# A change to a kernel

A Trainium2 kernel in raw Bass. Each change is traced through the code before it is run; then its result is given, and at the end why.

## The inputs

From the reference program:

~~~python
kernel_name = 'mk_perceiver_d1_seqx_r2_f9faf3'
~~~

The reference program's inputs, by name, type and shape:

~~~text
x: float32 [16, 64, 512]
ctx_1024: float32 [16, 512, 512]
L0_xattn_Wq: float32 [512, 1024]
L0_xattn_bq: float32 [1024]
L0_xattn_Wk: float32 [512, 1024]
L0_xattn_bk: float32 [1024]
L0_xattn_Wv: float32 [512, 1024]
L0_xattn_bv: float32 [1024]
L0_xattn_Wo: float32 [1024, 512]
L0_xattn_bo: float32 [512]
L0_xattn_ln_gamma: float32 [512]
L0_xattn_ln_beta: float32 [512]
L0_attn_Wq: float32 [512, 512]
L0_attn_bq: float32 [512]
L0_attn_Wk: float32 [512, 512]
L0_attn_bk: float32 [512]
L0_attn_Wv: float32 [512, 512]
L0_attn_bv: float32 [512]
L0_attn_Wo: float32 [512, 512]
L0_attn_bo: float32 [512]
L0_ffn_W1: float32 [8, 512, 2048]
L0_ffn_b1: float32 [8, 2048]
L0_ffn_W2: float32 [8, 2048, 512]
L0_ffn_b2: float32 [8, 512]
L0_ffn_Wr: float32 [512, 8]
L0_ffn_br: float32 [8]
~~~

## The kernel

This version passes the check below. Parts that the changes do not touch are left out, as marked.

~~~python
from contextlib import ExitStack
import numpy as np
import concourse.bass as bass
from concourse import mybir
F32 = mybir.dt.float32
F32R = mybir.dt.float32r
BF16 = mybir.dt.bfloat16
U32 = mybir.dt.uint32
I32 = mybir.dt.int32
ALU = mybir.AluOpType
ACT = mybir.ActivationFunctionType
AX = mybir.AxisListType.X
KB = 1024
P = 128
def perceiver_block(nc, a, out):
    B, TB, D = 16, 64, 512
    T = B * TB
    NT = T // P
    KD = D // P
    NKEY = 512
    H1, HD1 = 16, 64
    HV = H1 * HD1
    NJ = HV // P
# ... lines 24 to 30 left out
    with ExitStack() as stack:
# ... lines 32 to 63 left out
        before = small("before", [P, P], BF16)
# ... lines 65 to 80 left out
        ctx = [[place(f"ctx{r}{i}", kb + 8 * i, [P, KD, NKEY], F32R) for i in range(2)] for r, kb in enumerate((c0 + 64, o + 16))]
# ... lines 82 to 93 left out
        x1_rows = nc.dram_tensor("x1_rows", (T, D), F32).ap()
        x1 = place("x1", c0 + 32, [P, NT, D])
# ... lines 96 to 137 left out
        def sem(name):
            return stack.enter_context(nc.semaphore(name))
# ... lines 140 to 145 left out
        NS = B * NJ
        HALF = NJ // 2
        x_in = a["x"].rearrange("(t p) d -> p t d", p=P)
        wo_in = a["Wo"].rearrange("(j p) n -> p j n", p=P)
# ... lines 150 to 170 stand in the diff
        raw_of += [(n + L_E) % 3 for n in range(10)] + [n % 4 for n in range(2 * E * NI - 10)]
        raw_turn = [raw_of[:n].count(r) for n, r in enumerate(raw_of)]
        def ctx_load(b, c):
            return L_CTX0 + c if b == 0 else number["ctx", b, c]
        def wo_load(k):
            return number["wo", k]
        def wa_load(t):
            return number["wa", t]
        def w_load(q, i):
            return L_E + q * NI + i
        mhalf_set, ident_in, columns_in = sem("mhalf_set"), sem("ident_in"), sem("columns_in")
        x_loaded = [sem(f"x_loaded{h}") for h in range(4)]
        raw_loaded = [sem(f"raw_loaded{r}") for r in range(4)]
        split_hi = sem("split_hi")
        split_done = [sem(f"split_done{r}") for r in range(4)]
        x_stats, x_pow, x_normal, bq_scaled = sem("x_stats"), sem("x_pow"), sem("x_normal"), sem("bq_scaled")
        xnT_psum, xnT_hi, xnT_lo = sem("xnT_psum"), sem("xnT_hi"), sem("xnT_lo")
        q_psum, q_done, bv_in, qbd_zero = sem("q_psum"), sem("q_done"), sem("bv_in"), sem("qbd_zero")
        k_psum, k_hi, k_lo, v_psum, v_done = (sem(n) for n in ("k_psum", "k_hi", "k_lo", "v_psum", "v_done"))
        qbd_hi, qbd_lo = sem("qbd_hi"), sem("qbd_lo")
        s_psum, s_max, s_exp, s_recip, p_done = (sem(n) for n in ("s_psum", "s_max", "s_exp", "s_recip", "p_done"))
# ... lines 192 to 198 stand in the diff
        bias_in, r_in = [sem(f"bias_in{v}") for v in range(4)], sem("r_in")
        qkv_psum, qk_done, rope_sin, rope_cos, rope_done = (sem(n) for n in ("qkv_psum", "qk_done", "rope_sin", "rope_cos", "rope_done"))
        v2_done = sem("v2_done")
        qkT_psum, qT2_done, kT2_done = sem("qkT_psum"), sem("qT2_done"), sem("kT2_done")
        s2_psum, s2_max, s2_exp, s2_recip, p2_done = (sem(n) for n in ("s2_psum", "s2_max", "s2_exp", "s2_recip", "p2_done"))
        p2T_psum, p2T_done, o2_psum, o2_hi, o2_lo = (sem(n) for n in ("p2T_psum", "p2T_done", "o2_psum", "o2_hi", "o2_lo"))
        x1_bias, d_psum, x2_done, x2_stat, x2_pow = (sem(n) for n in ("x1_bias", "d_psum", "x2_done", "x2_stat", "x2_pow"))
        e_norm, x2T_psum, x2T_done, lg_psum = (sem(n) for n in ("e_norm", "x2T_psum", "x2T_done", "lg_psum"))
        route_step, route_exp, seen, rank_psum, slot_step = (sem(n) for n in ("route_step", "route_exp", "seen", "rank_psum", "slot_step"))
        rows_sent = [sem(f"rows_sent{r}") for r in range(3)]
        first_sent = sem("first_sent")
        out_seeded = sem("out_seeded")
        spares_in, e_in, count_psum, count_done = sem("spares_in"), sem("e_in"), sem("count_psum"), sem("count_done")
        rows_in = [sem(f"rows_in{c}") for c in range(CH)]
        meta_in, b2_in = ([sem(f"{n}{r}") for r in range(2)] for n in ("meta_in", "b2_in"))
        ys_bias = sem("ys_bias")
        xgT_psum, xgT_hi, xgT_lo = sem("xgT_psum"), sem("xgT_hi"), sem("xgT_lo")
        h_psum, gelu_done, h_hi, h_lo = sem("h_psum"), sem("gelu_done"), sem("h_hi"), sem("h_lo")
        y_psum, y_ready, y_done, out_added, scattered = (sem(n) for n in ("y_psum", "y_ready", "y_done", "out_added", "scattered"))
        out_wide = [sem(f"out_wide{q}") for q in range(2 * E)]
        LAG = 3
        def turned_at(i):
            return {8: 0, 10: 1, 12: 2, 14: 3}.get(i)
# ... lines 222 to 227 left out
        def sync_program(sp):
            def fetch(n, src):
                r = raw_of[n]
                dst = raw[r][:] if len(src.shape) == 2 else raw[r][:].rearrange("p (a b) -> p a b", a=src.shape[1])
                if raw_turn[n]:
                    sp.wait_ge(split_done[r], raw_turn[n])
                sp.dma_start(dst, src).then_inc(raw_loaded[r], 16)
            sp.dma_start(ident[:], a["ident"]).then_inc(ident_in, 16)
            def load_x(h):
                sp.dma_start(xs[:, 2 * h:2 * h + 2, :], x_in[:, 2 * h:2 * h + 2, :]).then_inc(x_loaded[h], 16)
            def fetch_q(k):
                fetch(L_WQ + k, a["Wq"][k * P:(k + 1) * P, :])
# ... lines 240 to 244 left out
            for dst, name in ((bqc, "bq"), (bkc, "bk"), (b1c, "b1"), (cosb, "cos"), (sinb, "sin")):
# ... lines 246 to 255 stand in the diff
            sp.wait_ge(q_psum, 2 * NJ)
            sp.dma_start(bvb[:], a["bv"].partition_broadcast(P)).then_inc(bv_in, 16)
            sp.dma_start(gab[:], a["gamma"].partition_broadcast(P)).then_inc(c_vectors_in, 16)
            def fetch_wo(k):
                i = k % 4
                fetch(wo_load(k), wo_in[:, 2 * i:2 * i + 2, :])
            def fetch_attention(t):
                w, c = divmod(t, 2)
                src = a[("aWq", "aWk", "aWv", "aWo")[w]].rearrange("(k p) n -> p k n", p=P)
                fetch(wa_load(t), src[:, 2 * c:2 * c + 2, :])
            def first_residual(t):
                if t:
                    sp.wait_ge(x1_done, t)
                sp.dma_start(ya[:], residuals[0, t * P:(t + 1) * P]).then_inc(ya_in, 16)
            def second_residual(t):
                if t:
                    sp.wait_ge(nxT_psum, t)
                sp.dma_start(xc[:], residuals[1, t * P:(t + 1) * P]).then_inc(xc_in, 16)
            for n in range(NS):
                b, j = divmod(n, NJ)
                if n == 1:
# ... lines 277 to 284 stand in the diff
                    sp.wait_ge(residual_added, 32)
                    first_residual(0)
                    second_residual(0)
                elif n > 18 and n % 16 == 2:
                    first_residual(n // 16 - 1)
                elif n > 24 and n % 16 == 7:
                    second_residual(n // 16 - 1)
# ... lines 292 to 323 stand in the diff
                fetch(w_load(0, i), w12[0, i])
            for t in range(NT - 1):
                store_seed(sp, t)
            fetch(w_load(0, 3), w12[0, 3])
            store_seed(sp, NT - 1)
            for i in range(4, NI):
                if i == 13:
                    sp.wait_ge(out_seeded, SEEDS)
                    sp.wait_ge(e_norm, NT)
                fetch(w_load(0, i), w12[0, i])
            for q in range(1, E):
                for i in range(NI):
                    fetch(w_load(q, i), w12[q, i])
            sp.wait_ge(count_done, 2)
            most = sp.value_load(count[0:1, E:E + 1], min_val=0, max_val=T)
            with sp.If(most > WIDE):
                for q in range(E, 2 * E):
                    for i in range(NI):
                        fetch(w_load(q, i), w12[q - E, i])
            sp.wait_ge(out_added, 32 * E)
            sp.wait_ge(out_wide[E - 1], 32)
        def store_seed(sp, t):
            sp.wait_ge(x2_done, t + 1)
            sp.dma_start(out[t * P:(t + 1) * P, :], x1[:, t, :]).then_inc(out_seeded, 16)
            if t < CH:
                sp.dma_start(out[T + t * P:T + (t + 1) * P, :], x1[:, t, :]).then_inc(out_seeded, 16)
        SEEDS = 16 * (NT + CH)
        def tensor_program(pe):
# ... lines 352 to 404 left out
            def project_v(n):
                u, kt = divmod(n, HALF)
                b, g = divmod(u, 2)
                cs = slice(g * 512, g * 512 + 512)
                ks = slice(kt * P, (kt + 1) * P)
                if n == 0:
                    loaded(*range(L_WV, L_WV + 4))
                if n >= 2:
                    pe.wait_ge(v_done, n - 1)
                products(bank[2 + n % 2], split_pairs([pair(ctx[b % 2], slice(None), k, ks) for k in range(KD)],
                                                      [pair(Wv, slice(None), k, cs) for k in range(KD)])).then_inc(v_psum, 1)
            def project_k(n):
                b, j = divmod(n, NJ)
# ... lines 418 to 420 left out
                if j == 0:
                    loaded(ctx_load(b, 0), ctx_load(b, 1))
                if n >= 2:
                    pe.wait_ge(k_lo, 2 * n - 2)
                products(bank[n % 2], split_pairs([pair(Wk, slice(None), k, js) for k in range(KD)],
                                                  [pair(ctx[b % 2], slice(None), k) for k in range(KD)])).then_inc(k_psum, 1)
            def scores(n):
                v, j = divmod(n, HALF)
# ... lines 429 to 434 left out
                else:
                    pe.wait_ge(q_done, 2 * NJ)
# ... lines 437 to 444 left out
            def weigh(u):
                pe.wait_ge(pT_done, HALF * (u + 1))
                pe.wait_ge(v_done, HALF * (u + 1))
                if u:
                    pe.wait_ge(o_lo, u)
                if u >= 4:
                    pe.wait_ge(c_sum, u - 3)
                if u >= 8:
                    pe.wait_ge(nxT_lo, u // 4 - 1)
                for s in range(HALF):
# ... lines 455 to 461 left out
            def c_product(k):
                t, i = divmod(k, 4)
# ... lines 464 to 480 stand in the diff
                pe.wait_ge(nxT_lo, t + 1)
                if t == 0:
                    loaded(wa_load(2 * w), wa_load(2 * w + 1))
                    if w < 2:
                        pe.wait_ge(k_lo, 2 * NS)
                    else:
                        pe.wait_ge(v_done, NS)
                elif w == 0:
                    pe.wait_ge(qk_done, 2 * t - 1)
                    if t >= 2:
                        pe.wait_ge(o2_lo, t - 1)
                elif w == 1:
                    pe.wait_ge(qk_done, 2 * t)
                    if t >= 2:
                        pe.wait_ge(x2_done, t - 1)
                else:
                    pe.wait_ge(v2_done, t)
                products(bank[w], split_pairs([(nxall[:, k, rows], nxall[:, KD + k, rows]) for k in range(KD)],
                                              [pair(Wa[w], slice(None), k) for k in range(KD)])).then_inc(qkv_psum, 1)
# ... lines 500 to 517 left out
            for n in range(NS + 3):
                if n < NS:
# ... lines 520 to 528 stand in the diff
                if n >= 20 and n % 4 == 0:
                    c_product((n - 20) // 4)
                if n >= 37 and n % 16 == 5:
# ... lines 532 to 537 stand in the diff
                    loaded(wa_load(6), wa_load(7))
                products(bank[1], split_pairs([pair(o2, slice(None), g) for g in range(4)],
                                              [pair(Wa[3], slice(None), g) for g in range(4)])).then_inc(d_psum, 1)
            def turn_x2(t):
# ... lines 542 to 550 stand in the diff
                if t == 0:
# ... lines 552 to 578 left out
            def d_weigh(t):
# ... lines 580 to 591 left out
                                           PT2[h // 2][keys, at:at + TB], start=True, stop=True)
# ... lines 593 to 632 stand in the diff
                mm = pe.matmul(bank[7][:, 272:272 + E], ones[:], m[:, NT - 1, :], start=n == 0, stop=n == 1)
            mm.then_inc(count_psum, 1)
            def turn_rows(q, c):
# ... lines 636 to 638 left out
                elif c < 2:
# ... lines 640 to 643 left out
            def up(q, i, width):
# ... lines 645 to 650 left out
                elif n == 0:
# ... lines 652 to 673 left out
            def last_downs(q, width):
                chunks = -(-width // P)
                for c in range(chunks):
                    for i in range(NI - LAG, NI):
# ... lines 678 to 686 left out
                        elif c == chunks - 1:
# ... lines 688 to 729 left out
        def vector_program(v):
            def split_lo(n, lo, hi):
                r = raw_of[n]
                src = raw[r][:] if len(lo.shape) == 2 else raw[r][:].rearrange("p (a b) -> p a b", a=lo.shape[1])
                v.wait_ge(split_hi, n + 1)
                v.tensor_tensor(lo, src, hi, ALU.subtract).then_inc(split_done[r], 1)
# ... lines 736 to 774 left out
            v.wait_ge(q_psum, 2 * NJ)
# ... lines 776 to 780 left out
            def build_qbd(u):
                b, half = divmod(u, 2)
                for h in range(2):
# ... lines 784 to 786 left out
                    v.tensor_tensor(q[own, :, other], QO[own, HALF * half:HALF * (half + 1), b * TB:(b + 1) * TB], q[own, :, own], ALU.subtract
                                    ).then_inc(qbd_lo, 1)
            def evict_v(n):
                u, kt = divmod(n, HALF)
                cs = slice((u % 2) * 512, (u % 2) * 512 + 512)
                v.wait_ge(v_psum, n + 1)
                if n == 0:
                    v.wait_ge(bv_in, 16)
                if u >= 2 and kt == 0:
                    v.wait_ge(o_psum, HALF * (u - 1))
                v.tensor_tensor(V[u % 2][:, kt, :], bank[2 + n % 2], bvb[:, cs], ALU.add).then_inc(v_done, 1)
            def o_low(u):
                b, half = divmod(u, 2)
                hi = Ohi[:, HALF * half:HALF * (half + 1), b * TB:(b + 1) * TB]
                v.wait_ge(o_hi, u + 1)
                t, place_of = b // 2, slice(b % 2 * TB, (b % 2 + 1) * TB)
                if t == 0:
                    v.wait_ge(split_done[2], raw_of[:L_E].count(2))
                if 2 * t + half >= 3:
                    v.wait_ge(c_psum, 4 * (t - 1) + 2 * half)
                v.tensor_tensor(Olo[(2 * t + half) % 3][:, :, place_of], bank[7][:, 0:HALF * TB].rearrange("p (s q) -> p s q", s=HALF), hi, ALU.subtract
                                ).then_inc(o_lo, 1)
# ... lines 809 to 816 left out
            def c_add(k):
                t, i = divmod(k, 4)
                v.wait_ge(c_psum, k + 1)
                if i == 0:
                    v.wait_ge(ya_in, 16 * (t + 1))
                else:
                    v.wait_ge(c_sum, k)
                v.tensor_tensor(ya[:], bank[7], ya[:], ALU.add).then_inc(c_sum, 1)
                if i == 3:
                    row_stats(ya[:], 2, ya_stat, t, (c_sum, k + 1))
            def c_scale(t):
                v.wait_ge(ya_pow, t + 1)
                if t == 0:
                    v.wait_ge(c_vectors_in, 16)
                v.scalar_tensor_tensor(ya[:], ya[:], mv2[:, 2, 0:1], gab[:], ALU.subtract, ALU.mult).then_inc(c_norm, 1)
                v.wait_ge(c_norm, t + 1)
                v.wait_ge(xc_in, 16 * (t + 1))
                v.scalar_tensor_tensor(xc[:], ya[:], rstd2[:, 2, 0:1], xc[:], ALU.mult, ALU.add).then_inc(x1_done, 1)
                row_stats(xc[:], 3, x1_stat, t, (x1_done, t + 1))
            def c_shift(t):
                v.wait_ge(x1_pow, t + 1)
                v.scalar_tensor_tensor(rstd2[:, 3, 1:2], mv2[:, 3, 0:1], -1.0, rstd2[:, 3, 0:1], ALU.mult, ALU.mult).then_inc(x1_shift, 1)
            def nxT_low(t):
                src, rows = bank[7].rearrange("p (k q) -> p k q", k=KD), slice(t * P, (t + 1) * P)
                v.wait_ge(nxT_hi, t + 1)
# ... lines 842 to 848 stand in the diff
                        own, other = slice(64 * h, 64 * h + 64), slice(64 - 64 * h, 128 - 64 * h)
# ... lines 850 to 853 left out
                if 1 <= n <= NS:
                    m, r = n - 1, (n - 1) % 3
                    for h in range(2):
                        rows = slice(64 * h, 64 * h + 64)
                        v.wait_ge(s_exp, 3 * m + h + 1)
# ... lines 859 to 866 stand in the diff
                    v.wait_ge(s_recip, m + 1)
                    v.tensor_scalar(Pr[m % 2][:], Pr[m % 2][:], srec[:, r:r + 1], None, ALU.mult).then_inc(p_done, 1)
                if n % HALF == 2 and n // HALF + 1 < NS // HALF:
                    build_qbd(n // HALF + 1)
                if n >= 6 and n % HALF == 2:
                    o_low(n // HALF - 1)
                if n >= 20 and n % 4 == 0:
                    c_add((n - 20) // 4)
                if n >= 33 and n % 16 == 1:
                    c_scale(n // 16 - 2)
                if n >= 34 and n % 16 == 2:
                    c_shift(n // 16 - 2)
                if n >= 37 and n % 16 == 5:
                    nxT_low(n // 16 - 2)
# ... lines 881 to 945 left out
            def list_rows(t):
# ... lines 947 to 949 left out
                if t:
                    v.wait_ge(slot_step, first)
                v.tensor_tensor(place_of, bank[7][:, 256:256 + E], slot_from[:], ALU.add).then_inc(slot_step, 1)
                v.wait_ge(slot_step, first + 1)
                v.tensor_tensor(place_of, place_of, maskb[:, t, :], ALU.mult).then_inc(slot_step, 1)
                v.wait_ge(slot_step, first + 2)
                v.tensor_scalar(slot[:, t, :], place_of, NOWHERE, None, ALU.add).then_inc(slot_step, 1)
# ... lines 957 to 959 left out
            def d_out(t):
# ... lines 961 to 963 left out
                v.tensor_tensor(x1[:, t, :], bank[1], x1[:, t, :], ALU.add).then_inc(x2_done, 1)
# ... lines 965 to 967 left out
                v.bn_stats(bst[:, ring, :], x1[:, t, :]).then_inc(x2_stat, 1)
# ... lines 969 to 972 left out
            def norm_x2(t):
# ... lines 974 to 978 left out
                v.tensor_scalar(nx2[t % 3][:, 0:D], x1[:, t, :], mv2[:, ring, 0:1], rstd2[:, ring, 0:1], ALU.subtract, ALU.mult).then_inc(e_norm, 1)
# ... lines 980 to 984 left out
            def split_low(q, i):
                split_lo(w_load(q, i), Wh[i][1][:], Wh[i][0][:])
# ... lines 987 to 992 stand in the diff
                    d_bias(i, 0)
                if d_on(i, 1):
# ... lines 995 to 1020 stand in the diff
                        v.wait_ge(bias_in[2], 16)
                    if i >= 2:
# ... lines 1023 to 1035 stand in the diff
                    split_low(0, 0)
# ... lines 1037 to 1042 stand in the diff
                    list_rows(i - 2)
            v.tensor_copy(count[:, 0:E], bank[7][:, 272:272 + E]).then_inc(count_done, 1)
# ... lines 1045 to 1050 left out
            def weighted(q):
                for c in range(CH):
                    if q == E - 1:
                        v.wait_ge(y_ready, q + c + 1)
                    elif c == 0:
# ... lines 1056 to 1060 left out
            def job(q, more):
                for i in range(NI):
# ... lines 1063 to 1075 left out
                    if more and turned_at(i) is not None:
# ... lines 1077 to 1096 left out
        def scalar_program(s):
            def split_high(n, hi):
                r = raw_of[n]
                src = raw[r][:] if len(hi.shape) == 2 else raw[r][:].rearrange("p (a b) -> p a b", a=hi.shape[1])
                s.wait_ge(raw_loaded[r], 16 * (raw_turn[n] + 1))
                s.activation(hi, src, ACT.Copy).then_inc(split_hi, 1)
# ... lines 1103 to 1106 left out
                    s.activation(xs[:, t, :], xs[:, t, :], ACT.Identity, bias=nmr[:, t:t + 1], scale=rstd[:, t:t + 1]).then_inc(x_normal, 1)
            def xnT_high(t):
# ... lines 1109 to 1117 stand in the diff
            xnT_high(1)
            normal(1)
            for k in range(1, KD):
                split_high(L_WQ + k, Wq[0][:, k, :])
# ... lines 1122 to 1125 left out
            for half in range(2):
                for j in range(NJ):
# ... lines 1128 to 1130 left out
                    n = half * NJ + j
                    s.wait_ge(q_psum, n + 1)
                    if n == 0:
                        s.wait_ge(bq_scaled, 1)
# ... lines 1135 to 1141 stand in the diff
                        split_high(L_WV + n - 5, Wv[0][:, n - 5, :])
            def build_qbd(u):
                b, half = divmod(u, 2)
                if u >= 2:
                    s.wait_ge(s_psum, HALF * (u - 1))
                for h in range(2):
                    own, other = slice(64 * h, 64 * h + 64), slice(64 - 64 * h, 128 - 64 * h)
                    for dst in (own, other):
                        s.activation(qs[h][u % 2][dst, :, own], QO[own, HALF * half:HALF * (half + 1), b * TB:(b + 1) * TB], ACT.Copy).then_inc(qbd_hi, 1)
            def wo_high(k):
                if k:
                    s.wait_ge(c_psum, k)
                split_high(wo_load(k), Wo[0][:])
            def wa_high(t):
                w, c = divmod(t, 2)
                if t == 0:
                    s.wait_ge(v_psum, NS - NJ)
                elif t == 2:
                    s.wait_ge(k_psum, NS)
                elif t == 6:
                    s.wait_ge(o_psum, NS)
                    s.wait_ge(v_done, NS)
                split_high(wa_load(t), Wa[w][0][:, 2 * c:2 * c + 2, :])
            def nx_normal(t):
                s.wait_ge(x1_shift, t + 1)
                s.wait_ge(x1_out, 16 * (t + 1))
                s.activation(xc[:], xc[:], ACT.Identity, bias=rstd2[:, 3, 1:2], scale=rstd2[:, 3, 0:1]).then_inc(nx_done, 1)
            def nxT_high(t):
                s.wait_ge(nxT_psum, t + 1)
                s.activation(nxall[:, 0:KD, t * P:(t + 1) * P], bank[7].rearrange("p (k q) -> p k q", k=KD), ACT.Copy).then_inc(nxT_hi, 1)
            def o_high(u):
                b, half = divmod(u, 2)
                s.wait_ge(o_psum, HALF * (u + 1))
                s.activation(Ohi[:, HALF * half:HALF * (half + 1), b * TB:(b + 1) * TB], bank[7][:, 0:HALF * TB].rearrange("p (s q) -> p s q", s=HALF),
                             ACT.Copy).then_inc(o_hi, 1)
            s.wait_ge(q_done, 2 * NJ)
            s.wait_ge(qbd_zero, 4)
            build_qbd(0)
            for n in range(NS + 3):
                b, j = divmod(n, NJ)
# ... lines 1182 to 1191 stand in the diff
                    for h in range(2):
                        own = slice(64 * h, 64 * h + 64)
                        s.activation(kT[n % 2][h][own, :], bank[n % 2][own, :], ACT.Identity, bias=bkc[own, j:j + 1]).then_inc(k_hi, 1)
                if 0 <= n - 1 < NS:
# ... lines 1196 to 1198 left out
                        s.wait_ge(pT_psum, m - 1)
# ... lines 1200 to 1205 stand in the diff
                    build_qbd(n // HALF + 1)
                if n >= 6 and n % HALF == 2 and n < NS + 2:
                    o_high(n // HALF - 1)
                if 0 <= n - 2 < NS:
                    m = n - 2
                    s.wait_ge(pT_psum, m + 1)
# ... lines 1212 to 1225 stand in the diff
                if n >= 36 and n % 16 == 4:
                    nx_normal(n // 16 - 2)
                if n >= 37 and n % 16 == 5:
                    nxT_high(n // 16 - 2)
            o_high(NS // HALF - 1)
            def slot_left(i):
                if i < 6:
                    s.wait_ge(qkv_psum, 3 * (NT - 1) + i // 2 + 1)
                elif i < 8:
                    s.wait_ge(nxT_psum, NT)
                elif i == 8:
                    s.wait_ge(x1_bias, NT)
                    s.wait_ge(v2_done, NT)
                elif i == 9:
# ... lines 1240 to 1242 left out
                elif i == 10:
                    s.wait_ge(s2_psum, 2 * NT)
                    s.wait_ge(o2_psum, NT)
                elif i < 13:
                    s.wait_ge(d_psum, NT)
                elif i == 13:
# ... lines 1249 to 1251 left out
                elif i == 14:
# ... lines 1253 to 1259 left out
            def split_first(i):
                slot_left(i)
                split_high(w_load(0, i), Wh[i][0][:])
# ... lines 1263 to 1272 left out
            def turned_p(t, pair_of):
                s.wait_ge(p2T_psum, 2 * t + pair_of + 1)
                if t:
                    s.wait_ge(o2_psum, t)
# ... lines 1277 to 1302 stand in the diff
                    if t:
# ... lines 1304 to 1327 left out
            def rows_high(q, c):
# ... lines 1329 to 1331 left out
                elif c == 0:
# ... lines 1333 to 1335 left out
            def split_next(q, i):
                s.wait_ge(y_psum, NI * (q - 1) + i + 1)
                split_high(w_load(q, i), Wh[i][0][:])
# ... lines 1339 to 1347 left out
            def job(q, more):
                for i in range(NI):
# ... lines 1350 to 1364 left out
                    if more and turned_at(i) is not None:
# ... lines 1366 to 1384 left out
        def gpsimd_program(g):
            def split_lo(n, lo, hi):
                r = raw_of[n]
                src = raw[r][:] if len(lo.shape) == 2 else raw[r][:].rearrange("p (a b) -> p a b", a=lo.shape[1])
                g.wait_ge(split_hi, n + 1)
                g.tensor_tensor(lo, src, hi, ALU.subtract).then_inc(split_done[r], 1)
# ... lines 1391 to 1399 stand in the diff
                power(rstd[:, 2 * h:2 * h + 2], x_pow, x_stats, 6 * h + 5)
            for k in (1, 2):
                split_lo(L_WQ + k, Wq[1][:, k, :], Wq[0][:, k, :])
            for h in range(2, 4):
# ... lines 1404 to 1410 stand in the diff
            def vector_added(i, name, copied):
# ... lines 1412 to 1414 left out
            def wo_low(k):
                split_lo(wo_load(k), Wo[1][:], Wo[0][:])
            def wa_low(t):
                w, c = divmod(t, 2)
                split_lo(wa_load(t), Wa[w][1][:, 2 * c:2 * c + 2, :], Wa[w][0][:, 2 * c:2 * c + 2, :])
# ... lines 1420 to 1423 left out
            def x1_store(t):
# ... lines 1425 to 1432 stand in the diff
                if wo_split_at(n):
                    wo_low((n - 18) // 4)
# ... lines 1435 to 1445 left out
            wa_low(4)
# ... lines 1447 to 1456 stand in the diff
            def send_rows(t, experts):
                if experts.start == 0:
                    g.wait_ge(slot_step, 3 * t + 3)
# ... lines 1460 to 1462 left out
                    send_row(t, e_, rows_sent[t % 3])
# ... lines 1464 to 1478 stand in the diff
                    if i < NT:
# ... lines 1480 to 1482 left out
                    elif i == NT:
# ... lines 1484 to 1487 left out
                if i == NT:
                    g.wait_ge(slot_step, 3 * (NT - 1))
                    send_row(NT - 2, 0, first_sent)
# ... lines 1491 to 1497 stand in the diff
                at = e_ * T + first * P
# ... lines 1499 to 1529 left out
            g.wait_ge(slot_step, 3 * NT)
# ... lines 1531 to 1585 left out
def kernel(**inputs):
# ... lines 1587 to 1589 left out
    E, D, HID = g["L0_ffn_W1"].shape
# ... lines 1591 to 1615 left out
~~~

## The check

Each version is built for the chip and then run in the instruction-level simulator with its race detector on. The run must end, and the outputs must be finite and agree with the reference within bounds. A version can fail by a data race, a semaphore race, a deadlock, NaN or inf, wrong values, a read of memory that it has not written, or a refusal by the build. The simulator fills memory that was never written with NaN and refuses most reads of bytes that still belong to an earlier tile.

## Change 1, to the kernel above

~~~diff
--- before.py
+++ after.py
@@ -150,21 +150,22 @@
         w12 = a["W12"]
         NBURST = 4 * NT
         def ctx_split_at(n):
-            return n % 8 == 3 and n < NS - 8
+            return {3: 0, 5: 1}.get(n % 8) if n < NS - 8 else None
+        def values_at(n):
+            return {NS - 3: (NS - 5, NS - 4), NS - 2: (NS - 3, NS - 2), NS - 1: (NS - 1,)}.get(n, (n - 2,) if 2 <= n < NS - 3 else ())
         def wo_split_at(n):
             return n % 4 == 2 and 18 <= n < NS
         L_WQ, L_CTX0, L_WK, L_WV = 0, 4, 6, 10
         number = {}
         for n in range(NS):
-            if ctx_split_at(n):
-                for c in range(2):
-                    number["ctx", n // 8 + 1, c] = 14 + len(number)
+            if ctx_split_at(n) is not None:
+                number["ctx", n // 8 + 1, ctx_split_at(n)] = 14 + len(number)
             if wo_split_at(n):
                 number["wo", (n - 18) // 4] = 14 + len(number)
             if n == NS - 4:
                 for c in range(2):
                     number["wa", c] = 14 + len(number)
-        for key in [("wa", c) for c in range(2, 6)] + [("wo", NBURST - 4), ("wa", 6), ("wa", 7)] + [("wo", NBURST - 4 + c) for c in range(1, 4)]:
+        for key in [("wa", c) for c in range(2, 8)] + [("wo", NBURST - 4 + c) for c in range(4)]:
             number[key] = 14 + len(number)
         L_E = 14 + len(number)
         raw_of = [n if n < L_CTX0 else n % 3 if n < 14 else n % 2 for n in range(L_E)]
@@ -192,7 +193,8 @@
         pT_psum, pT_done, o_psum, o_hi, o_lo = (sem(n) for n in ("pT_psum", "pT_done", "o_psum", "o_hi", "o_lo"))
         norm_out, x_copied, residual_added = sem("norm_out"), sem("x_copied"), sem("residual_added")
         c_vectors_in = sem("c_vectors_in")
-        ya_in, xc_in, x1_out, x1_in = (sem(n) for n in ("ya_in", "xc_in", "x1_out", "x1_in"))
+        ya_in, xc_in, x1_out = (sem(n) for n in ("ya_in", "xc_in", "x1_out"))
+        x1_in = [sem(f"x1_in{h}") for h in range(3)]
         c_psum, c_sum, ya_stat, ya_pow, c_norm = (sem(n) for n in ("c_psum", "c_sum", "ya_stat", "ya_pow", "c_norm"))
         x1_done, x1_stat, x1_pow, x1_shift = (sem(n) for n in ("x1_done", "x1_stat", "x1_pow", "x1_shift"))
         nx_done, nxT_psum, nxT_hi, nxT_lo = (sem(n) for n in ("nx_done", "nxT_psum", "nxT_hi", "nxT_lo"))
@@ -246,10 +248,10 @@
                 sp.dma_start(dst[:], a[name]).then_inc(columns_in, 16)
             load_x(2)
             load_x(3)
-            def fetch_ctx(b):
-                for c in range(2):
-                    fetch(ctx_load(b, c), a["ctxT"][b, :, 2 * c:2 * c + 2, :])
-            fetch_ctx(0)
+            def fetch_ctx(b, c):
+                fetch(ctx_load(b, c), a["ctxT"][b, :, 2 * c:2 * c + 2, :])
+            fetch_ctx(0, 0)
+            fetch_ctx(0, 1)
             for first, src in ((L_WK, "Wk"), (L_WV, "Wv")):
                 for k in range(KD):
                     fetch(first + k, a[src][k * P:(k + 1) * P, :])
@@ -277,8 +279,8 @@
                     sp.dma_start(residuals[1], a["x"]).then_inc(x_copied, 16)
                 if j == 0:
                     sp.dma_start(lists[b * WIDE:(b + 1) * WIDE, :], a["spare_rows"]).then_inc(spares_in, 16)
-                if ctx_split_at(n):
-                    fetch_ctx(b + 1)
+                if ctx_split_at(n) is not None:
+                    fetch_ctx(b + 1, ctx_split_at(n))
                 if wo_split_at(n):
                     fetch_wo((n - 18) // 4)
                 if n == 18:
@@ -292,32 +294,32 @@
                 if n == NS - 4:
                     fetch_attention(0)
                     fetch_attention(1)
-            for t in range(2, 6):
-                fetch_attention(t)
+            fetch_attention(2)
+            fetch_attention(3)
             sp.wait_ge(v_psum, NS)
             def fetch_bias(v):
                 sp.dma_start(absb[v][:], a[("abq", "abk", "abv", "abo")[v]].partition_broadcast(P)).then_inc(bias_in[v], 16)
             def fetch_x1(t):
                 sp.wait_ge(x1_out, 16 * (t + 1))
-                sp.dma_start(x1[:, t, :], x1_rows[t * P:(t + 1) * P]).then_inc(x1_in, 16)
+                sp.dma_start(x1[:, t, :], x1_rows[t * P:(t + 1) * P]).then_inc(x1_in[max(t - NT + 3, 0)], 16)
             for v in range(3):
                 fetch_bias(v)
-            first_residual(NT - 1)
-            fetch_wo(NBURST - 4)
+            for t in range(4, 8):
+                fetch_attention(t)
             fetch_bias(3)
             for t in range(NT - 2):
                 fetch_x1(t)
-            fetch_attention(6)
-            fetch_attention(7)
-            fetch_wo(NBURST - 3)
-            second_residual(NT - 1)
+            first_residual(NT - 1)
+            fetch_wo(NBURST - 4)
             sp.dma_start(brb[:], a["br"].partition_broadcast(P)).then_inc(r_in, 16)
             sp.dma_start(wrp[:], a["Wr"].rearrange("(k p) e -> p k e", p=P)).then_inc(r_in, 16)
             for dst, name in ((before, "before"), (ones, "ones"), (slot_from, "slot_from"), (row_of, "row_of")):
                 sp.dma_start(dst[:], a[name]).then_inc(e_in, 16)
+            fetch_wo(NBURST - 3)
             fetch_x1(NT - 2)
-            for k in range(NBURST - 2, NBURST):
-                fetch_wo(k)
+            second_residual(NT - 1)
+            fetch_wo(NBURST - 2)
+            fetch_wo(NBURST - 1)
             fetch_x1(NT - 1)
             sp.wait_ge(c_psum, NBURST)
             for i in range(3):
@@ -464,17 +466,23 @@
                 rows = slice(t * P, (t + 1) * P)
                 loaded(wo_load(k))
                 pe.wait_ge(o_lo, min(k + 4, NS // HALF))
-                if k > NBURST - 4:
+                if k >= NBURST - 4:
                     pe.wait_ge(nxT_lo, NT - 1)
+                if k >= NBURST - 3:
                     pe.wait_ge(c_sum, k)
+                if k >= NBURST - 2:
+                    pe.wait_ge(slot_step, 3 * (k - NBURST + 3))
                 low = Olo[(2 * t + i // 2) % 3]
                 products(bank[7], split_pairs([(Ohi[:, 2 * i + jj, rows], low[:, (2 * i + jj) % HALF, :]) for jj in range(2)],
                                               [pair(Wo, slice(None), jj) for jj in range(2)])).then_inc(c_psum, 1)
             def c_turn(t):
                 pe.wait_ge(nx_done, t + 1)
-                pe.wait_ge(c_sum, min(4 * t + 5, NBURST))
-                if t == NT - 1:
-                    pe.wait_ge(slot_step, 6)
+                if t < NT - 2:
+                    pe.wait_ge(c_sum, 4 * t + 5)
+                elif t == NT - 2:
+                    pe.wait_ge(o_lo, NS // HALF)
+                elif t == NT - 1:
+                    pe.wait_ge(slot_step, 12)
                 transposes(bank[7], [xc[:, k * P:(k + 1) * P] for k in range(KD)]).then_inc(nxT_psum, 1)
             def project(t, w):
                 rows = slice(t * P, (t + 1) * P)
@@ -520,9 +528,9 @@
                     project_k(n)
                 if 0 <= n - 1 < NS:
                     scores(n - 1)
-                if 0 <= n - 2 < NS:
-                    project_v(n - 2)
-                if NS <= n:
+                for m in values_at(n):
+                    project_v(m)
+                if NS <= n < NS + 2:
                     project(0, n - NS)
                 if n >= 6 and n % HALF == 2:
                     weigh(n // HALF - 1)
@@ -532,6 +540,7 @@
                     c_turn(n // 16 - 2)
                 if 0 <= n - 2 < NS:
                     turn(n - 2)
+            project(0, 2)
             def d_out(t):
                 pe.wait_ge(o2_lo, t + 1)
                 if t == 0:
@@ -542,9 +551,9 @@
                 pe.wait_ge(e_norm, t + 1)
                 if t:
                     pe.wait_ge(slot_step, 3 * t)
-                else:
-                    pe.wait_ge(c_sum, NBURST)
-                if t == 2:
+                if t <= 2:
+                    pe.wait_ge(c_sum, NBURST - 2 + t)
+                elif t == 4:
                     pe.wait_ge(nxT_lo, NT)
                 transposes(bank[7], [nx2[t % 3][:, k * P:(k + 1) * P] for k in range(KD)]).then_inc(x2T_psum, 1)
             def logits(t):
@@ -593,40 +602,38 @@
                 mm.then_inc(o2_psum, 1)
             for i in range(NT + 2):
                 if i == 0:
-                    c_product(NBURST - 4)
                     project(1, 0)
-                    c_turn(NT - 2)
                     project(1, 1)
                 if 1 < i < NT:
                     project(i, 0)
-                    if i == 4:
-                        c_turn(NT - 1)
                     project(i, 1)
+                    if i <= 4:
+                        c_product(NBURST - 5 + i)
                 if d_on(i, 1):
                     turn_p(i - 1, 0)
                     turn_p(i - 1, 1)
+                if i == 1:
+                    c_turn(NT - 2)
+                elif i == 6:
+                    c_turn(NT - 1)
                 if d_on(i, 2):
                     turn_x2(i - 2)
                 if 0 < i < NT:
                     project(i, 2)
-                if i == 1:
-                    c_product(NBURST - 2)
                 if d_on(i, 1):
                     d_weigh(i - 1)
                 if d_on(i, 2):
                     logits(i - 2)
                 if d_on(i, 0):
                     d_turn(i)
-                if i == 0:
-                    c_product(NBURST - 3)
                 if i == NT - 1:
                     d_scores(i)
                 if d_on(i, 1):
                     d_out(i - 1)
-                if i == 1:
-                    c_product(NBURST - 1)
                 if i < NT - 1:
                     d_scores(i)
+                if i == 1:
+                    c_product(NBURST - 4)
                 if d_on(i, 2):
                     rank(i - 2)
             for n, m in enumerate((maskb, maskc)):
@@ -842,7 +849,7 @@
                 v.tensor_tensor(nxall[:, KD:2 * KD, rows], src, nxall[:, 0:KD, rows], ALU.subtract).then_inc(nxT_lo, 1)
             v.wait_ge(qbd_zero, 4)
             build_qbd(0)
-            for n in range(NS + 2):
+            for n in range(NS + 1):
                 if n < NS:
                     j = n % NJ
                     for h in range(2):
@@ -859,8 +866,8 @@
                         v.tensor_tensor(Pr[m % 2][rows, :], bank[4 + h][rows, :], Pr[m % 2][rows, :], ALU.add).then_inc(s_max, 1)
                     v.wait_ge(s_max, 3 * m + 2)
                     v.tensor_reduce(smn[:, r:r + 1], Pr[m % 2][:], AX, ALU.max, negate=True).then_inc(s_max, 1)
-                if n >= 2:
-                    evict_v(n - 2)
+                for unit in values_at(n):
+                    evict_v(unit)
                 if 1 <= n <= NS:
                     v.wait_ge(s_exp, 3 * m + 3)
                     v.reciprocal(srec[:, r:r + 1], ssum[:, r:r + 1]).then_inc(s_recip, 1)
@@ -987,6 +994,8 @@
             for i in range(NT + 2):
                 if d_on(i, 2):
                     d_out(i - 2)
+                if i == 6:
+                    c_shift(NT - 1)
                 if d_on(i, 1):
                     d_share(i - 1, 0)
                 if d_on(i, 0):
@@ -995,26 +1004,23 @@
                     d_share(i - 1, 1)
                 if d_on(i, 2):
                     norm_x2(i - 2)
-                if i == 2:
-                    c_scale(NT - 1)
-                if i == 3:
-                    c_shift(NT - 1)
                 if d_on(i, 0):
                     d_rope(i, 0)
-                if i == 0:
-                    c_shift(NT - 2)
-                    o_low(NS // HALF - 1)
-                    c_add(NBURST - 4)
-                if i == 4:
-                    nxT_low(NT - 1)
+                if i == 5:
+                    c_scale(NT - 1)
                 if i == NT + 1:
                     split_low(0, 1)
                     split_low(0, 2)
                 if d_on(i, 0):
                     d_bias(i, 1)
+                    if 2 <= i <= 4:
+                        c_add(NBURST - 5 + i)
                     d_rope(i, 1)
                 if i == 0:
-                    nxT_low(NT - 2)
+                    c_scale(NT - 2)
+                    o_low(NS // HALF - 1)
+                if i == 6:
+                    nxT_low(NT - 1)
                 if d_on(i, 0):
                     v.wait_ge(qkv_psum, 3 * i + 3)
                     if i == 0:
@@ -1023,13 +1029,11 @@
                         v.wait_ge(o2_psum, i - 1)
                     v.tensor_tensor(vn[i % 2][:], bank[2], absb[2][:], ALU.add).then_inc(v2_done, 1)
                 if i == 0:
-                    c_add(NBURST - 3)
+                    c_shift(NT - 2)
                 if i == 1:
-                    c_add(NBURST - 2)
+                    nxT_low(NT - 2)
                 if d_on(i, 1):
                     o2_low(i - 1)
-                if i == 1:
-                    c_add(NBURST - 1)
                 if d_on(i, 2):
                     route(i - 2)
                 if i == NT:
@@ -1037,6 +1041,8 @@
                 if d_on(i, 0):
                     d_max(i, 0)
                     d_max(i, 1)
+                if i == 1:
+                    c_add(NBURST - 4)
                 if i == NT + 1:
                     v.wait_ge(count_psum, 1)
                 if d_on(i, 2):
@@ -1109,9 +1115,8 @@
                 src = bank[t % 2].rearrange("p (k q) -> p k q", k=KD)
                 s.wait_ge(xnT_psum, t + 1)
                 s.activation(xnT[0][:, :, t * P:(t + 1) * P], src, ACT.Copy).then_inc(xnT_hi, 1)
-            def ctx_high(b):
-                for c in range(2):
-                    split_high(ctx_load(b, c), ctx[b % 2][0][:, 2 * c:2 * c + 2, :])
+            def ctx_high(b, c):
+                split_high(ctx_load(b, c), ctx[b % 2][0][:, 2 * c:2 * c + 2, :])
             normal(0)
             split_high(L_WQ, Wq[0][:, 0, :])
             xnT_high(0)
@@ -1135,7 +1140,8 @@
                     s.activation(QO[:, j, half * 512:half * 512 + 512], bank[2 + n % 6], ACT.Identity, bias=bqs[:, j:j + 1], scale=SCALE1
                                  ).then_inc(q_done, 1)
                     if n == 0:
-                        ctx_high(0)
+                        ctx_high(0, 0)
+                        ctx_high(0, 1)
                     elif n < 5:
                         split_high(L_WK + n - 1, Wk[0][:, n - 1, :])
                     elif n < 9:
@@ -1182,10 +1188,6 @@
                 if n < NS:
                     if n == 0:
                         s.wait_ge(norm_out, 16)
-                    if ctx_split_at(n):
-                        if b:
-                            s.wait_ge(v_psum, n - 3)
-                        ctx_high(b + 1)
                     s.wait_ge(k_psum, n + 1)
                     if n >= 2:
                         s.wait_ge(s_psum, n - 1)
@@ -1200,6 +1202,9 @@
                     for h in range(2):
                         rows, other = slice(64 * h, 64 * h + 64), slice(64 - 64 * h, 128 - 64 * h)
                         s.activation(Pr[m % 2][rows, :], bank[4 + h][other, :], ACT.Copy).then_inc(s_exp, 1)
+                    if n == NS - 1:
+                        wa_high(2)
+                        wa_high(3)
                     s.wait_ge(s_max, 3 * m + 3)
                     s.activation(Pr[m % 2][:], Pr[m % 2][:], ACT.Exp, bias=smn[:, r:r + 1], accum_out=ssum[:, r:r + 1]).then_inc(s_exp, 1)
                 if n % HALF == 2 and n // HALF + 1 < NS // HALF:
@@ -1212,14 +1217,15 @@
                     if m >= HALF:
                         s.wait_ge(o_psum, m - HALF + 1)
                     s.activation(PT[m % HALF][:], bank[6], ACT.Copy).then_inc(pT_done, 1)
+                if ctx_split_at(n) is not None:
+                    if b:
+                        s.wait_ge(v_psum, NJ * b)
+                    ctx_high(b + 1, ctx_split_at(n))
                 if wo_split_at(n):
                     wo_high((n - 18) // 4)
                 if n == NS - 4:
                     wa_high(0)
                     wa_high(1)
-                if n == NS - 1:
-                    wa_high(2)
-                    wa_high(3)
                 if n == NS:
                     wa_high(4)
                     wa_high(5)
@@ -1277,26 +1283,25 @@
                 s.activation(PT2[pair_of][:], bank[3 + pair_of], ACT.Copy).then_inc(p2T_done, 1)
             for i in range(NT + 2):
                 if i == 0:
-                    wo_high(NBURST - 4)
-                    nx_normal(NT - 2)
-                    nxT_high(NT - 2)
                     wa_high(6)
                     wa_high(7)
-                    wo_high(NBURST - 3)
-                if i == 1:
-                    wo_high(NBURST - 2)
+                elif i == 1:
+                    nx_normal(NT - 2)
+                elif i <= 4:
+                    wo_high(NBURST - 5 + i)
                 if d_on(i, 1):
                     d_exp(i - 1, 0)
                     d_exp(i - 1, 1)
-                if i == 4:
-                    nxT_high(NT - 1)
+                if i == 6:
+                    nx_normal(NT - 1)
                 if d_on(i, 1):
                     turned_p(i - 1, 0)
                     turned_p(i - 1, 1)
                 if i == 1:
-                    wo_high(NBURST - 1)
-                if i == 3:
-                    nx_normal(NT - 1)
+                    nxT_high(NT - 2)
+                    wo_high(NBURST - 4)
+                elif i == 6:
+                    nxT_high(NT - 1)
                 if d_on(i, 2):
                     t = i - 2
                     s.wait_ge(x2T_psum, t + 1)
@@ -1391,9 +1396,8 @@
             def power(x, done, ready, n):
                 g.wait_ge(ready, n)
                 g.tensor_tensor(x, x, mhalf[:, 0:x.shape[1]], ALU.pow).then_inc(done, 1)
-            def ctx_low(b):
-                for c in range(2):
-                    split_lo(ctx_load(b, c), ctx[b % 2][1][:, 2 * c:2 * c + 2, :], ctx[b % 2][0][:, 2 * c:2 * c + 2, :])
+            def ctx_low(b, c):
+                split_lo(ctx_load(b, c), ctx[b % 2][1][:, 2 * c:2 * c + 2, :], ctx[b % 2][0][:, 2 * c:2 * c + 2, :])
             g.memset(mhalf[:], -0.5).then_inc(mhalf_set, 1)
             g.wait_ge(mhalf_set, 1)
             for h in range(2):
@@ -1404,7 +1408,8 @@
                 power(rstd[:, 2 * h:2 * h + 2], x_pow, x_stats, 6 * h + 5)
             g.wait_ge(x_normal, NT)
             g.dma_start(residuals[0].rearrange("(t p) d -> p t d", p=P), xs[:]).then_inc(norm_out, 16)
-            ctx_low(0)
+            ctx_low(0, 0)
+            ctx_low(0, 1)
             for first, w in ((L_WK, Wk), (L_WV, Wv)):
                 for k in (1, 3):
                     split_lo(first + k, w[1][:, k, :], w[0][:, k, :])
@@ -1425,8 +1430,8 @@
                 g.wait_ge(x1_done, t + 1)
                 g.dma_start(x1_rows[t * P:(t + 1) * P], xc[:]).then_inc(x1_out, 16)
             for n in range(NS):
-                if ctx_split_at(n):
-                    ctx_low(n // 8 + 1)
+                if ctx_split_at(n) is not None:
+                    ctx_low(n // 8 + 1, ctx_split_at(n))
                 if n == 4:
                     vector_added(0, "bo", norm_out)
                     vector_added(1, "beta", x_copied)
@@ -1447,10 +1452,8 @@
             wa_low(5)
             x1_store(NT - 2)
             x1_power(NT - 2)
-            wo_low(NBURST - 4)
             wa_low(6)
             wa_low(7)
-            wo_low(NBURST - 3)
             def send_row(t, e_, sent_on):
                 g.indirect_dma_start(lists, bass.IndirectOffsetOnAxis(slot[:, t, e_:e_ + 1], 0), nx2[t % 3][:], None,
                                      bounds_check=SLOTS - 1, oob_is_err=False).then_inc(sent_on, 16)
@@ -1464,15 +1467,16 @@
             g.memset(maskc[:, 0, :], 0.0).then_inc(seen, 1)
             for i in range(NT + 2):
                 if i == 1:
-                    wo_low(NBURST - 2)
-                    wo_low(NBURST - 1)
-                if i == 2:
+                    wo_low(NBURST - 4)
+                if i == 5:
                     ya_power(NT - 1)
                 if 3 <= i < NT:
                     send_rows(i - 3, range(0, 2))
                 if d_on(i, 2):
                     power(rstd2[:, (i - 2) % 2, 0:1], x2_pow, x2_stat, 3 * (i - 2) + 3)
-                if i == 2:
+                if 2 <= i <= 4:
+                    wo_low(NBURST - 5 + i)
+                elif i == 5:
                     x1_store(NT - 1)
                     x1_power(NT - 1)
                 if d_on(i, 3):
@@ -1491,7 +1495,10 @@
                 if d_on(i, 0):
                     if i == 0:
                         g.wait_ge(bias_in[3], 16)
-                    g.wait_ge(x1_in, 16 * (i + 1))
+                    if i == 0:
+                        g.wait_ge(x1_in[0], 16 * (NT - 2))
+                    elif i >= NT - 2:
+                        g.wait_ge(x1_in[i - NT + 3], 16)
                     g.tensor_tensor(x1[:, i, :], x1[:, i, :], absb[3][:], ALU.add).then_inc(x1_bias, 1)
             def fetch_rows(q):
                 e_, first = q % E, CH * (q // E)
~~~

### Trace

1. Hunks in order.
 - Numbering: `ctx_split_at` returns 0 or 1, new `values_at`, key order wa 2..7 then wo 28..31.
 - `x1_in` becomes three semaphores.
 - Sync: ctx halves fetched apart; tail order of biases, Wa, x1, residuals, Wo changes.
 - PE: waits of `c_product`, `c_turn`, `turn_x2`; V units through `values_at`; `project(0, 2)` after the loop; late bursts at i=1..4, turns at 1 and 6.
 - Vector: loop NS+1, `evict_v` through `values_at`, late c steps moved.
 - Scalar: ctx halves, `wa_high(2)`/`(3)` earlier, late steps moved.
 - GpSimd: the same moves, x1_in waits.

2. Does every engine keep the split order? NT=8, NJ=8, NS=128, NBURST=32. ctx takes n=3,5,11,13..., 30 numbers; wo k=0..27 at n=18..126; wa 0,1 at n=124; then wa 2..7, wo 28..31, so L_E=14+70=84. Sync: wo27 at 126, wa 2,3, wa 4..7, wo 28, 29, 30, 31. Scalar: wo27 at n=126, wa 2,3 at 127, wa 4,5 at 128, wa 6,7 at i=0, wo28 at i=1, and `NBURST - 5 + i` = 29,30,31 at i=2..4. GpSimd has wa 6,7, then 28 at i=1 and 29..31. All agree. The value 0 of `ctx_split_at` is tested with `is not None`, so the first half is not skipped.

3. Is ctx overwritten early? `ctx_high(b + 1, c)` writes ctx[(b+1)%2], last read by V units of b-1, the last being 8b-1. `s.wait_ge(v_psum, NJ * b)` asks for exactly 8b units, and the K products of b-1 precede them on PE. At b=1, n=11, it needs 8 units, issued by PE n=9. Closed.

4. V units: n=2..124 give 0..122; 125 gives 123,124; 126 gives 125,126; 127 gives 127; 128 gives none. All 128 once. PE unit 124 waits v_done 123 (unit 122, Vector n=124); unit 126 waits 125 (unit 124, Vector n=125); unit 127 waits 126 (Vector n=126). `evict_v(124)` waits o_psum 120, `weigh(29)` at PE n=122. `weigh(30)` needs v_done 124, met at Vector n=125. No cycle.

5. Vector stops at n=128. `c_add(27)` sits at n=128 and stays; `c_scale(6)`, once n=129, is now at i=0. `weigh(31)` needs c_sum 28, o_lo 31 and nxT_lo 6 (n=117): all met.

6. `wa_high(2)` at n=127 waits k_psum 128, already waited for at that n. Its loads need the splits of wa1 and wo27, whose scalar halves are at n=124 and 126. wa4 is fetched after v_psum 128, reached at PE n=127. No cycle in the printed lines.

7. Bank 7 in the tail.
 - PE i=1: `c_turn(6)` waits o_lo 32, so the last weigh is drained. `c_product(28)` waits nxT_lo 7.
 - i=2: `c_product(29)` waits c_sum 29; `turn_x2(0)` waits c_sum 30; then rank(0).
 - i=3: `c_product(30)` waits slot_step 3 and c_sum 30; `turn_x2(1)` waits c_sum 31.
 - i=4: `c_product(31)` waits slot_step 6 and c_sum 31; `turn_x2(2)` waits c_sum 32.
 - i=6: `c_turn(7)` waits slot_step 12, list_rows(3) at i=5; `turn_x2(4)` waits nxT_lo 8.
 Each reader finishes before the next writer. The Trainium skill's PSUM page makes a same-bank access by two engines at once an error; these waits keep the pairs apart.

8. Does the tail cycle? At i=2 PE waits for wo29: Scalar starts i=2 with it after c_psum 29; GpSimd reaches `wo_low(29)` after the power that needs `d_out(0)` on Vector, fed by PE at i=1. Vector's `c_add(29)` comes after `d_bias(2, 1)`, fed by `project(2, 1)`, issued before `c_product(29)`. i=3 and 4 repeat this. i=5: GpSimd `ya_power(7)`, then x2_pow, which lets Vector pass `norm_x2(3)` to `c_scale(7)`, then `x1_store(7)`. i=6: `c_shift(7)`, `nx_normal(7)`, `c_turn(7)`, `nxT_high`, `nxT_low(7)` before `project(7, 0)`. It moves.

9. xc and ya. `first_residual(7)` waits x1_done 7; `second_residual(7)` waits nxT_psum 7, made by `c_turn(6)` at PE i=1, before `c_scale(7)` needs it at i=5. Sync reaches it after wo29's fetch, which needs the split of wa7, done before the GpSimd tail loop. `nx_normal(6)` waits x1_out 112, so the store has read xc.

10. x1_in: t=0..5 use index 0 with total 96, awaited in full at i=0; t=6 and 7 use 1 and 2, each 16. The DMA page's warning about partial counts of DMAs sharing a semaphore is met, since 96 is every increment. GpSimd at i=0 needs no `x1_store(7)` for it.

11. Are x1 and absb[3] written too early? `fetch_x1(0)` no longer stands behind x1_done 7, but follows `sp.wait_ge(v_psum, NS)` and x1_out. The placements beneath c0+32 are largely left out; if Wv lies there, v_psum 128 closes it. brb and wrp now stand behind wo28's fetch, which needs the split of wa6, hence o_psum 128.

12. Olo: `o_low(31)` writes slot 15%3=0 after c_psum 26, past products 24 and 25; products 28..31 read slots 2 and 0. raw[2], possibly over Olo, is fetched after c_psum 32. Wo is guarded by `s.wait_ge(c_psum, k)`.

13. One place stays open: `d_bias(0, 1)` and `d_rope(0, 1)` now run before `o_low(31)`, so with qkv_psum 2 only, while `turn(127)` and `weigh(31)` may still read Pr, PT and V. Ohi, Olo and Wo also live until i=4 and xc until i=6. Whether anything the D phase writes shares their bytes is in left-out lines; no printed line shows an overlap. `vn` waits qkv_psum 3, now issued after `weigh(31)`.

14. Forecast: nothing printed fails. The riskiest new access is `c_product(30)` into bank 7 between routing steps, closed by `pe.wait_ge(slot_step, 3 * (k - NBURST + 3))`. The remaining risk is a race through a hidden alias in step 13.

Verdict before the run: it passes the check (chance of passing: 77 in 100).

### Result

The version passed the check. It also gave the right result on a Trainium2 chip.

## Why change 1 passed

A near version failed with a semaphore race:

~~~text
SemaphoreRace: Pool (I-48337) waits for semaphore $151 x1_in >= 16, which can be met by SP (I-434) (incremented it to 16) and also by SP (I-444) (incremented it to 96): on hardware the wait may pass after either.
~~~

From that version to this one:

~~~diff
--- before.py
+++ after.py
@@ -194,5 +194,6 @@
         norm_out, x_copied, residual_added = sem("norm_out"), sem("x_copied"), sem("residual_added")
         c_vectors_in = sem("c_vectors_in")
-        ya_in, xc_in, x1_out, x1_in = (sem(n) for n in ("ya_in", "xc_in", "x1_out", "x1_in"))
+        ya_in, xc_in, x1_out = (sem(n) for n in ("ya_in", "xc_in", "x1_out"))
+        x1_in = [sem(f"x1_in{h}") for h in range(3)]
         c_psum, c_sum, ya_stat, ya_pow, c_norm = (sem(n) for n in ("c_psum", "c_sum", "ya_stat", "ya_pow", "c_norm"))
         x1_done, x1_stat, x1_pow, x1_shift = (sem(n) for n in ("x1_done", "x1_stat", "x1_pow", "x1_shift"))
@@ -301,5 +302,5 @@
             def fetch_x1(t):
                 sp.wait_ge(x1_out, 16 * (t + 1))
-                sp.dma_start(x1[:, t, :], x1_rows[t * P:(t + 1) * P]).then_inc(x1_in, 16)
+                sp.dma_start(x1[:, t, :], x1_rows[t * P:(t + 1) * P]).then_inc(x1_in[max(t - NT + 3, 0)], 16)
             for v in range(3):
                 fetch_bias(v)
@@ -1495,5 +1496,8 @@
                     if i == 0:
                         g.wait_ge(bias_in[3], 16)
-                    g.wait_ge(x1_in, 16 * (i + 1))
+                    if i == 0:
+                        g.wait_ge(x1_in[0], 16 * (NT - 2))
+                    elif i >= NT - 2:
+                        g.wait_ge(x1_in[i - NT + 3], 16)
                     g.tensor_tensor(x1[:, i, :], x1[:, i, :], absb[3][:], ALU.add).then_inc(x1_bias, 1)
             def fetch_rows(q):
~~~

The easiest place to break was `x1_in`. Sync issues six x1 loads back to back, each adding 16, with none waiting for another.

In the near version all shared one semaphore, and Pool waited for `16 * (i + 1)`. The message says the wait `x1_in >= 16` can be met by I-434 (to 16) and by I-444 (to 96). These are likely the first and sixth loads.

The printed version gives t=0..5 `x1_in[0]` and waits once for `16 * (NT - 2)` = 96, the sum of every increment. Loads 6 and 7 each have their own semaphore and wait for 16.

The rule comes from the message and the Trainium skill's DMA page: a partial count of DMAs that share a semaphore and are not ordered among themselves does not show which one landed.

The earlier kernel kept `x1_in` with the same wait. There Sync fetched wa 6, wa 7 and wo 29 after x1 0..5, and Pool split all three before its first x1 wait. That likely ordered the wait behind the loads for the checker. In the changed order wa 6 and wa 7 precede the x1 loads, and that cover is gone.

In bank 7, `pe.wait_ge(slot_step, 3 * (k - NBURST + 3))` and the `c_sum` waits keep bursts and routing apart.

The trace in hindsight. The forecast was right. Step 10 decided the point that the near version failed on: six loads of 16 make 96, awaited in full, and one semaphore each for t=6 and 7. Steps 7 and 8 close bank 7 and the order of the tail.



Step 13 left open hidden aliases of Pr, PT, V, Ohi, Olo, Wo and xc, and step 11 the bytes beneath x1; both rest on left-out placements. The passing check settles them for the checker. The right result on the chip agrees, but one result does not exclude a rare race. Step 6 also rests on printed lines only.

To carry over. When a change moves DMA loads that share a semaphore, or the other waits that stood between them and their consumer, check that each wait asks for the total of all increments that can be in flight, or that each load has its own semaphore, or that every increment a wait does not count is ordered after that wait or after the increments it counts.
